# A change to a kernel

A Trainium2 kernel in raw Bass. Each change is traced through the code before it is run; then its result is given, and at the end why.

## The inputs

The reference program's inputs, by name, type and shape:

~~~text
x: float32 [128, 64, 384]
adj: int32 [128, 64, 64]
L0_gnn_W1: float32 [384, 384]
L0_gnn_b1: float32 [384]
L0_gnn_W2: float32 [384, 384]
L0_gnn_b2: float32 [384]
L0_gnn_W3: float32 [384, 384]
L0_gnn_b3: float32 [384]
L0_gnn_W4: float32 [384, 384]
L0_gnn_b4: float32 [384]
L1_gnn_E: float32 [80, 128]
L1_gnn_Wadj: float32 [384, 384]
L1_gnn_badj: float32 [384]
L1_gnn_Wrev: float32 [384, 384]
L1_gnn_brev: float32 [384]
L1_gnn_Wself: float32 [384, 384]
L1_gnn_bself: float32 [384]
L1_gnn_Wr: float32 [384, 128]
L1_gnn_br: float32 [384]
L1_gnn_Wrr: float32 [384, 128]
L1_gnn_brr: float32 [384]
~~~

## The kernel

This version passes the check below. Parts that the changes do not touch are left out, as marked.

~~~python
from contextlib import ExitStack
import concourse.bass as bass
from concourse import mybir
F32 = mybir.dt.float32
F32R = mybir.dt.float32r
F16 = mybir.dt.float16
I32 = mybir.dt.int32
ALU = mybir.AluOpType
ACT = mybir.ActivationFunctionType
AX = mybir.AxisListType
P = 128
GRAPHS, N, D = 128, 64, 384
TILES = 4
W = TILES * P
ST = GRAPHS * N // W
C = D // P
R = 128
REL, REL_REV = 1, 41
EPS = 1e-5
H_SCALE = 64.0
F_SCALE = 1024.0
ATT_SCALE = 1.0 / (28.0 * H_SCALE * H_SCALE)
# ... lines 23 to 32 stand in the diff
J_FT, J_AT = 32, 33
J_HT = 36
N_SELF, N_ADJ, N_REV = (1, 2, 7, 10), (3, 5, 8, 11), (4, 6, 9, 12)
class Turn:
    def __init__(self, it, u):
        self.it, self.u = it, u
    def plus(self, n):
        return Turn(self.it, self.u + n)
    @property
    def par(self):
        return self.u % 2
    @property
    def index(self):
        return self.it * 2 + self.u
    def count(self, per, k):
        return self.it * (2 * per) + (self.u * per + k)
    def dma(self, per, k):
        return (self.it + self.u // 2) * (16 * per) + 16 * k
def wait(eng, sem, value):
    if isinstance(value, int) and value <= 0:
        return
    eng.wait_ge(sem, value)
def build(nc, x, adj, w0, b0, E, w1, b1, Wr, br, Wrr, brr, out):
# ... lines 56 to 60 left out
    with ExitStack() as ctx:
        def sb(name, shape, dt=F32):
            return ctx.enter_context(nc.sbuf_tensor(name, shape, dt))
        def sem(name):
            return ctx.enter_context(nc.semaphore(name))
        bank = [ctx.enter_context(nc.psum_tensor(f"bank{i}", [P, 512], F32)) for i in range(8)]
        def ps(job, n=512):
            return bank[job % 8][:, 0:n]
        names = ("G", "W34T", "W3T", "WadjT", "WrevT", "WselfT")
# ... lines 70 to 77 stand in the diff
        b3c = sb("b3c", [P, C])
        b3m = sb("b3m", [P, C, P])
        tb = sb("tb", [P, C])
        bias0 = sb("bias0", [P, D])
        b4bc = sb("b4bc", [P, D])
        rows = sb("rows", [64, D])
        rows_b = sb("rows_b", [64, D])
        rows_r = sb("rows_r", [64, D], F32R)
        rank = sb("rank", [64, D], F32R)
        id32 = sb("id32", [P, P])
        id16 = sb("id16", [P, P], F16)
        minus_half = sb("minus_half", [P, TILES])
        xin = sb("xin", [P, 2, TILES, D])
        x1 = sb("x1", [P, 2, TILES, D])
        h = sb("h", [P, TILES, D])
        h_hi = sb("h_hi", [P, 2, TILES, D], F16)
        h_lo = sb("h_lo", [P, 2, TILES, D], F16)
        h2_hi = sb("h2_hi", [P, TILES, D], F16)
        h2_lo = sb("h2_lo", [P, TILES, D], F16)
        hT = sb("hT", [P, C, W])
        hT_hi = sb("hT_hi", [P, C, W], F32R)
        hT_lo = sb("hT_lo", [P, C, W], F32R)
        tT = sb("tT", [P, C, W])
# ... lines 101 to 108 left out
        adj_i = sb("adj_i", [P, 2, TILES, N], I32)
        mask = sb("mask", [P, 2 * TILES, N])
        neg = sb("neg", [P, 2 * TILES, N])
        edges = sb("edges", [P, TILES, N])
        adj_b = sb("adj_b", [P, 2, TILES, 2 * P], F16)
        deg = sb("deg", [P, 2, TILES])
        ind = sb("ind", [P, 2, TILES])
        noedge = sb("noedge", [P, TILES])
        degc = sb("degc", [P, 2, TILES])
        rdeg = sb("rdeg", [P, 2, TILES])
# ... lines 119 to 124 stand in the diff
        esum = sb("esum", [P, 2 * TILES])
        rsum = sb("rsum", [P, 2 * TILES])
        rsd = sb("rsd", [P, TILES])
        z = sb("z", [P, TILES, N])
        zx = sb("zx", [P, TILES, N])
        zm = sb("zm", [P, TILES, N])
# ... lines 131 to 134 left out
        AT = sb("AT", [P, TILES, P])
        fa_hi = sb("fa_hi", [P, TILES, 2 * P], F16)
        fa_lo = sb("fa_lo", [P, TILES, 2 * P], F16)
        x1_flat = x1[:].rearrange("p a t d -> p (a t d)")
# ... lines 139 to 146 stand in the diff
        w_in = [sem(f"w_in{i}") for i in range(5)]
        c_in = sem("c_in")
        ident_ready, consts_ready, zeros_ready = sem("ident_ready"), sem("consts_ready"), sem("zeros_ready")
        prep_dve, prep_full, prep_hi, prep_lo = sem("prep_dve"), sem("prep_full"), sem("prep_hi"), sem("prep_lo")
        yz_full = sem("yz_full")
        hT_full = sem("hT_full")
        t_full = sem("t_full")
# ... lines 154 to 156 left out
        att_full = sem("att_full")
# ... lines 158 to 165 left out
        s_tT = sem("s_tT")
        s_h2 = sem("s_h2")
        s_h2_hi = sem("s_h2_hi")
        s_adjT = sem("s_adjT")
# ... lines 170 to 175 stand in the diff
        s_h_hi = sem("s_h_hi")
        s_fT_hi = sem("s_fT_hi")
        s_AT = sem("s_AT")
        s_af_hi = sem("s_af_hi")
        v_yz_lo = sem("v_yz_lo")
        v_hT_lo = sem("v_hT_lo")
        v_x1 = sem("v_x1")
# ... lines 183 to 191 left out
        v_a = sem("v_a")
# ... lines 193 to 203 left out
        g_xb = sem("g_xb")
        g_rstd = sem("g_rstd")
        g_rstd0 = sem("g_rstd0")
        g_h_lo = sem("g_h_lo")
# ... lines 208 to 215 stand in the diff
            body(Turn(0, 1))
            with eng.Fori(1, ST // 2 - 1) as it:
                body(Turn(it, 0))
                body(Turn(it, 1))
            body(Turn(ST // 2 - 1, 0))
            last(Turn(ST // 2 - 1, 1))
# ... lines 222 to 224 left out
        def _(sp):
            def load(t):
                sp.dma_start(xin[:, t.par], x_v[t.index]).then_inc(x_in[t.par], 16)
            def load_adj(t):
# ... lines 229 to 242 stand in the diff
            sp.dma_start(W2n, natural(Wrev)).then_inc(w_in[3], 16)
            sp.wait_ge(prep_full, FULL["W3T"] + 2)
            sp.dma_start(W3n, natural(Wself)).then_inc(w_in[4], 16)
            def turn(t):
                if not is_last(t, 2):
                    sp.wait_ge(g_xb, t.count(4, 4))
                    load(t.plus(2))
                    sp.wait_ge(v_adj, t.count(7, 7))
                    load_adj(t.plus(2))
                for i in range(TILES):
                    wait(sp, v_out, t.count(4, i + 1))
                    sp.dma_start(out_v[t.index][:, i], x1[:, t.par, i]).then_inc(out_sent[t.par], 16)
            turns(sp, turn, turn)
            for par in range(2):
                sp.wait_ge(out_sent[par], 16 * TILES * ST // 2)
        @block.gpsimd
        def _(pool):
            nc.gpsimd.memset(id32[:], 0.0).then_inc(zeros_ready, 1)
# ... lines 261 to 265 left out
            nc.gpsimd.memset(minus_half[:], -0.5).then_inc(consts_ready, 1)
            nc.gpsimd.memset(relL[:], 0.0).then_inc(consts_ready, 1)
            nc.gpsimd.memset(rows_b[:], 0.0).then_inc(consts_ready, 1)
            for m in (adj_b, Fn, An):
                nc.gpsimd.memset(m[:], 0.0).then_inc(consts_ready, 1)
# ... lines 271 to 277 left out
            def norm0(t):
                wait(pool, s_h_hi, t.count(4, 0))
                rstd_of(t, (v_ve0, t.count(1, 1)), g_rstd0, 0, slice(0, TILES))
                wait(pool, yz_full, t.count(6, -6))
                for i in range(TILES):
                    pool.wait_ge(s_h_hi, t.count(4, i + 1))
                    nc.gpsimd.tensor_tensor(h_lo[:, t.par, i], h[:, i], h_hi[:, t.par, i],
                                            ALU.subtract).then_inc(g_h_lo, 1)
            def add_bias(t):
                wait(pool, out_sent[t.par], t.dma(4, 0))
                pool.wait_ge(x_in[t.par], t.dma(1, 1))
                for i in range(TILES):
                    nc.gpsimd.tensor_tensor(x1[:, t.par, i], xin[:, t.par, i], bias0[:], ALU.add).then_inc(g_xb, 1)
            def join_hT(t):
                for c in range(C):
                    pool.wait_ge(v_hT_lo, t.count(3, c + 1))
                    wait(pool, att_full, t.count(1, 0))
                    nc.gpsimd.tensor_tensor(hT[:, c], hT_hi[:, c].bitcast(F32), hT_lo[:, c].bitcast(F32),
                                            ALU.add).then_inc(g_hT, 1)
            def turn(t):
                if not is_last(t, 1):
                    join_hT(t.plus(1))
                    add_bias(t.plus(1))
                for i in range(TILES):
                    rstd_of(t, (v_ve, t.count(4, i + 1)), g_rstd, 1, slice(i, i + 1))
                if not is_last(t, 2):
# ... lines 304 to 323 stand in the diff
            act.dma_start(b4bc[:], row(b0[3]).broadcast_to([P, D])).then_inc(c_in, 16)
            act.dma_start(relE[:, 0:1], E[REL:REL + 1, :].rearrange("a r -> r a"), allow_slow_non_contiguous=True).then_inc(c_in, 16)
# ... lines 326 to 335 stand in the diff
                for i in range(TILES):
                    act.wait_ge(s_h, t.count(4, i + 1))
                    nc.scalar.activation(h_hi[:, t.par, i], h[:, i], ACT.Copy).then_inc(s_h_hi, 1)
            def copy_hT(t):
                for c in range(C):
                    act.wait_ge(hT_full, t.count(3, c + 1))
# ... lines 342 to 348 stand in the diff
                nc.scalar.activation(adj_b[:, t.par, :, 0:P],
                                     bank[J_ADJT % 8][:].bitcast(F16)[:, 0:W].rearrange("p (t i) -> p t i", t=TILES),
                                     ACT.Copy).then_inc(s_adjT, 1)
            def copy_drow(t):
                act.wait_ge(drow_full, t.count(1, 1))
                nc.scalar.activation(drow[:, t.par], bank[J_ADJT % 8][0:64].bitcast(F16)[:, W:2 * W],
                                     ACT.Copy).then_inc(s_drow, 1)
            def norm1(t, i):
                act.wait_ge(v_nmr, t.count(4, i + 1))
                if i == 0 and not is_last(t, 1):
                    wait(act, g_h_lo, t.plus(1).count(4, 4))
                nc.scalar.activation(h[:, i], x1[:, t.par, i], ACT.Relu, bias=nmr[:, 1, i:i + 1],
# ... lines 361 to 369 stand in the diff
                act.wait_ge(fT_full, t.count(1, 1))
                nc.scalar.activation(fa_hi[:, :, 0:P], ps(J_FT).rearrange("p (t i) -> p t i", t=TILES),
                                     ACT.Copy, scale=F_SCALE).then_inc(s_fT_hi, 1)
                act.wait_ge(aT_full, t.count(1, 1))
                nc.scalar.activation(AT[:], ps(J_AT).rearrange("p (t i) -> p t i", t=TILES),
                                     ACT.Copy).then_inc(s_AT, 1)
            def copy_af(t):
                act.wait_ge(af_full, t.count(1, 1))
                nc.scalar.activation(fa_hi[:, :, P:2 * P], ps(J_AT).rearrange("p (t i) -> p t i", t=TILES),
                                     ACT.Copy, scale=F_SCALE).then_inc(s_af_hi, 1)
            def pair(job):
                return bank[job % 8][:].rearrange("p (t i) -> p t i", t=2)
            def turn(t):
                n = t.plus(1)
                more = not is_last(t, 1)
                for k in range(2 * C):
                    act.wait_ge(yz_full, t.count(6, k + 1))
# ... lines 387 to 394 stand in the diff
                    copy_adjT(n)
# ... lines 396 to 401 stand in the diff
                    nc.scalar.activation(yz_hi[:, k % C, 2 * (k // C):2 * (k // C) + 2], pair(J_AGG[k]),
# ... lines 403 to 415 stand in the diff
                    copy_fT(n)
                    copy_af(n)
# ... lines 418 to 435 stand in the diff
            turns(act, turn, turn)
        @block.vector
        def _(dve):
            def norm0_stats(t):
                dve.wait_ge(x_in[t.par], t.dma(1, 1))
                for i in range(TILES):
                    nc.vector.bn_stats(st6[:, 0, i], xin[:, t.par, i]).then_inc(v_st0, 1)
                dve.wait_ge(v_st0, t.count(4, 4))
                nc.vector.memset(spacer[:], 0.0)
                for i in range(TILES):
                    nc.vector.bn_aggr(mv[:, 0, i], st6[:, 0, i]).then_inc(v_mv0, 1)
                dve.wait_ge(v_mv0, t.count(4, 4))
                wait(dve, g_rstd0, t.count(1, 0))
                nc.vector.tensor_scalar(ve[:, 0], mv[:, 0, :, 1], EPS, H_SCALE ** -2, ALU.add,
                                        ALU.mult).then_inc(v_ve0, 1)
            def norm0_shift(t):
                dve.wait_ge(g_rstd0, t.count(1, 1))
                wait(dve, s_h, t.count(4, 0))
                nc.vector.scalar_tensor_tensor(out=nmr[:, 0], in0=mv[:, 0, :, 0], scalar=-1.0, in1=rstd[:, 0],
                                               op0=ALU.mult, op1=ALU.mult).then_inc(v_nmr0, 1)
            def split_hT(t, c):
                dve.wait_ge(s_hT_hi, t.count(3, c + 1))
                nc.vector.tensor_tensor(hT_lo[:, c], ps(J_HT + c), hT_hi[:, c].bitcast(F32),
                                        ALU.subtract).then_inc(v_hT_lo, 1)
            def masks(t):
                adj_f = mask[:, 0:TILES]
                dve.wait_ge(adj_in[t.par], t.dma(1, 1))
                nc.vector.tensor_copy(adj_f, adj_i[:, t.par]).then_inc(v_adj, 1)
                dve.wait_ge(v_adj, t.count(7, 1))
                nc.vector.tensor_scalar(mask[:, TILES:], adj_f, -1.0, 1.0, ALU.mult, ALU.add).then_inc(v_adj, 1)
                nc.vector.tensor_scalar(neg[:, 0:TILES], adj_f, -1.0, BIG, ALU.add, ALU.mult).then_inc(v_adj, 1)
                nc.vector.tensor_scalar(neg[:, TILES:], adj_f, -BIG, None, ALU.mult).then_inc(v_adj, 1)
                nc.vector.tensor_reduce(deg[:, 0], adj_f, AX.X, ALU.add).then_inc(v_adj, 1)
                if isinstance(t.it, int) and t.index == 0:
                    dve.wait_ge(consts_ready, 8)
                for g in range(2):
                    r = slice(g * N, (g + 1) * N)
                    nc.vector.tensor_copy(adj_b[r, t.par, :, P + g * N:P + (g + 1) * N],
                                          mask[r, 0:TILES]).then_inc(v_adj, 1)
            def degrees(t):
# ... lines 476 to 493 left out
                nc.vector.tensor_scalar(rdeg_h[:, t.par], rdeg[:], 1.0 / H_SCALE, None, ALU.mult).then_inc(v_dcol, 1)
                nc.vector.tensor_tensor(edges[:], mask[:, 0:TILES],
                                        noedge[:].unsqueeze(2).broadcast_to([P, TILES, N]),
                                        ALU.add).then_inc(v_dcol, 1)
            def residual0(t, i):
                dve.wait_ge(x1_full, t.count(4, i + 1))
                dve.wait_ge(g_xb, t.count(4, i + 1))
                nc.vector.tensor_tensor(x1[:, t.par, i], ps(J_X1[i], D),
                                        x1[:, t.par, i], ALU.add).then_inc(v_x1, 1)
                dve.wait_ge(v_x1, t.count(4, i + 1))
# ... lines 504 to 508 left out
                nc.vector.tensor_scalar(ve[:, 1, i:i + 1], mv[:, 1, i, 1:2], EPS, H_SCALE ** -2, ALU.add,
                                        ALU.mult).then_inc(v_ve, 1)
            def norm1_shift(t, i):
                dve.wait_ge(g_rstd, t.count(4, i + 1))
                nc.vector.scalar_tensor_tensor(out=nmr[:, 1, i:i + 1], in0=mv[:, 1, i, 0:1], scalar=-1.0,
                                               in1=rstd[:, 1, i:i + 1], op0=ALU.mult, op1=ALU.mult).then_inc(v_nmr, 1)
# ... lines 515 to 533 stand in the diff
                                        ALU.subtract).then_inc(v_a, 1)
            def weights(t):
                dve.wait_ge(s_exp, t.count(1, 1))
                nc.vector.tensor_reduce(esum[:], e[:], AX.X, ALU.add).then_inc(v_f, 1)
                dve.wait_ge(v_f, t.count(8, 2))
                nc.vector.reciprocal(rsum[:], esum[:]).then_inc(v_f, 1)
                dve.wait_ge(v_f, t.count(8, 3))
                nc.vector.tensor_tensor(rsd[:], rsum[:, 0:TILES], rdeg[:, 0], ALU.mult).then_inc(v_f, 1)
                dve.wait_ge(v_f, t.count(8, 4))
                nc.vector.tensor_tensor(z[:], e[:, 0:TILES], rsd[:].unsqueeze(2).broadcast_to([P, TILES, N]),
                                        ALU.mult).then_inc(v_f, 1)
                for g in range(2):
                    r = slice(g * N, (g + 1) * N)
                    last = nc.vector.tensor_tensor(An[r, :, r], e[r, TILES:],
                                                   rsum[r, TILES:].unsqueeze(2).broadcast_to([N, TILES, N]),
                                                   ALU.mult)
                last.then_inc(v_An, 1)
            def fusion(t):
                dve.wait_ge(s_zexp, t.count(1, 1))
                nc.vector.tensor_tensor(zm[:], zx[:], edges[:], ALU.mult).then_inc(v_f, 1)
                dve.wait_ge(v_f, t.count(8, 6))
                nc.vector.tensor_reduce(fsum[:], zm[:], AX.X, ALU.add).then_inc(v_f, 1)
                dve.wait_ge(v_f, t.count(8, 7))
                nc.vector.reciprocal(frec[:], fsum[:]).then_inc(v_f, 1)
                dve.wait_ge(v_f, t.count(8, 8))
                for g in range(2):
                    r = slice(g * N, (g + 1) * N)
                    last = nc.vector.tensor_tensor(Fn[r, :, r], zm[r],
                                                   frec[r].unsqueeze(2).broadcast_to([N, TILES, N]), ALU.mult)
                last.then_inc(v_Fn, 1)
# ... lines 564 to 589 left out
            def split_yz(t, k):
                dve.wait_ge(s_yz_hi, t.count(6, k + 1))
                part = slice(2 * (k % 2), 2 * (k % 2) + 2)
# ... lines 593 to 596 left out
            def split_agg(t, k):
                dve.wait_ge(s_agg_hi, t.count(6, k + 1))
                part = slice(2 * (k // C), 2 * (k // C) + 2)
                nc.vector.tensor_tensor(yz_lo[:, k % C, part], bank[J_AGG[k] % 8][:].rearrange("p (t i) -> p t i", t=2),
                                        yz_hi[:, k % C, part].bitcast(F32), ALU.subtract).then_inc(v_agg_lo, 1)
# ... lines 602 to 605 left out
            def turn(t):
                n, m = t.plus(1), t.plus(2)
                more, more2 = not is_last(t, 1), not is_last(t, 2)
                for k in range(2 * C):
                    split_yz(t, k)
                if more:
                    masks(n)
# ... lines 613 to 617 left out
                if more:
                    degrees(n)
                split_h2(t, 1)
                residual0(t, 2)
                norm1_shift(t, 2)
# ... lines 623 to 630 stand in the diff
                for c in range(C):
                    split_h2T(t, c)
                for k in range(C, 2 * C):
                    split_agg(t, k)
                if more:
                    shift_scores(n)
                if more2:
                    norm0_stats(m)
                if more:
                    weights(n)
                result(t, 0)
                if more:
                    fusion(n)
                if more2:
                    norm0_shift(m)
# ... lines 646 to 656 left out
                if more2:
                    split_hT(m, 1)
                    split_hT(m, 2)
            first = Turn(0, 0)
            norm0_stats(first)
            norm0_shift(first)
            dve.wait_ge(c_in, 16 * 18)
            dve.wait_ge(consts_ready, 8)
            nc.vector.tensor_copy(b3m[:], b3c[:].unsqueeze(2).broadcast_to([P, C, P])).then_inc(prep_dve, 1)
            for k in range(2):
                nc.vector.tensor_copy(relL[:, k, k:k + LO + 1:LO],
                                      relE[:, k:k + 1].broadcast_to([P, 2])).then_inc(prep_dve, 1)
            def split_weight(name):
                for c in range(C):
                    dve.wait_ge(prep_hi, names.index(name) * C + c + 1)
                    nc.vector.tensor_tensor(w_lo[name][:, c], prep_bank(name, c), w_hi[name][:, c].bitcast(F32),
# ... lines 673 to 679 stand in the diff
            split_weight("W34T")
# ... lines 681 to 694 stand in the diff
            nc.vector.tensor_copy(rows_r[:], rows[:]).then_inc(prep_dve, 1)
            nc.vector.tensor_copy(rank[0:LO], rows[0:LO]).then_inc(prep_dve, 1)
# ... lines 697 to 714 stand in the diff
                split_hT(Turn(0, 1), c)
            turns(dve, turn, turn)
        @block.tensor
        def _(pe):
            def chunk(c):
                return slice(c * P, (c + 1) * P)
            def group(to, products):
                for k, (lhsT, rhs) in enumerate(products):
                    last = nc.tensor.matmul(to, lhsT, rhs, start=(k == 0), stop=(k == len(products) - 1))
                return last
            def three(l_hi, l_lo, r_hi, r_lo):
                return [(l_hi, r_hi), (l_hi, r_lo), (l_lo, r_hi)]
            def hT_job(t):
                pe.wait_ge(s_h, t.count(4, 4))
                for c in range(C):
                    for i in range(TILES):
                        last = nc.tensor.transpose(ps(J_HT + c)[:, chunk(i)], h[:, i, chunk(c)], id32[:])
                    last.then_inc(hT_full, 1)
# ... lines 733 to 743 stand in the diff
                for i in range(TILES):
                    last = nc.tensor.transpose(to[:, chunk(i)], adj_b[:, t.par, i, P:2 * P], id16[:])
                last.then_inc(adjT_full, 1)
            def drow_job(t):
                pe.wait_ge(v_dcol, t.count(11, 11))
                pe.wait_ge(s_adjT, t.count(1, 1))
                to = bank[J_ADJT % 8][:].bitcast(F16)
                for i in range(TILES):
                    last = nc.tensor.transpose(to[:, W + i * P:W + (i + 1) * P],
                                               dcol[:, i].rearrange("p a b -> p (a b)"), id16[:])
                last.then_inc(drow_full, 1)
            def att_job(t):
                pe.wait_ge(s_tT, t.count(3, 3))
                pe.wait_ge(g_hT, t.count(3, 3))
                for i in range(TILES):
                    last = group(ps(J_ATT)[:, chunk(i)], [(tT[:, c, chunk(i)], hT[:, c, chunk(i)]) for c in range(C)])
                last.then_inc(att_full, 1)
            def fT_job(t):
                pe.wait_ge(v_Fn, t.count(1, 1))
                for i in range(TILES):
                    last = nc.tensor.transpose(ps(J_FT)[:, chunk(i)], Fn[:, i], id32[:])
                last.then_inc(fT_full, 1)
                for i in range(TILES):
                    last = nc.tensor.transpose(ps(J_AT)[:, chunk(i)], An[:, i], id32[:])
                last.then_inc(aT_full, 1)
            def af_job(t):
                pe.wait_ge(s_AT, t.count(1, 1))
                for i in range(TILES):
                    last = group(ps(J_AT)[:, chunk(i)], [(Fn[:, i], AT[:, i])])
# ... lines 773 to 789 left out
            def yz_job(t, k):
                for half in range(2):
                    i, c = 2 * (k % 2) + half, k // 2
                    last = group(ps(J_YZ + k)[:, half * 2 * P:(half + 1) * 2 * P],
                                 three(h_hi[:, t.par, i, chunk(c)], h_lo[:, t.par, i, chunk(c)],
                                       fa_hi[:, i], fa_lo[:, i]))
                last.then_inc(yz_full, 1)
            def agg_job(t, k):
                for half in range(2):
                    i, c = 2 * (k // C) + half, k % C
                    last = group(ps(J_AGG[k])[:, half * 2 * P:(half + 1) * 2 * P],
                                 [(h2_hi[:, i, chunk(c)], adj_b[:, t.par, i]),
                                  (h2_lo[:, i, chunk(c)], adj_b[:, t.par, i])])
                last.then_inc(agg_full, 1)
            def turn(t):
                n, m = t.plus(1), t.plus(2)
                more, more2 = not is_last(t, 1), not is_last(t, 2)
                pe.wait_ge(v_fT_lo, t.count(1, 1))
                pe.wait_ge(v_af_lo, t.count(1, 1))
                pe.wait_ge(g_h_lo, t.count(4, 4))
                for k in range(2 * C):
                    if k == 2:
                        wait(pe, v_out, t.count(4, 0))
                    if k >= 4 and more:
# ... lines 814 to 821 stand in the diff
                if more:
                    adjT_job(n)
# ... lines 824 to 837 stand in the diff
                    pe.wait_ge(s_h2, t.count(4, i + 1))
                    for c in range(C):
                        last = nc.tensor.transpose(ps(J_H2T + c)[:, chunk(i)], h[:, i, chunk(c)], id32[:])
                        if i == TILES - 1:
# ... lines 842 to 847 stand in the diff
                pe.wait_ge(s_drow, t.count(1, 1))
                pe.wait_ge(v_h2T_lo, t.count(3, 3))
                pe.wait_ge(v_agg_lo, t.count(6, 3))
# ... lines 851 to 862 left out
                if more:
# ... lines 864 to 866 left out
                if more:
                    af_job(n)
                pe.wait_ge(v_out, t.count(4, 3))
                if more2:
                    hT_job(m)
                rev_job(3)
            def transposed(name, natural_w):
                for c in range(C):
# ... lines 875 to 924 stand in the diff
          "L0_gnn_b4", "L1_gnn_E", "L1_gnn_Wadj", "L1_gnn_badj", "L1_gnn_Wrev", "L1_gnn_brev", "L1_gnn_Wself",
          "L1_gnn_bself", "L1_gnn_Wr", "L1_gnn_br", "L1_gnn_Wrr", "L1_gnn_brr")
def kernel(**inputs):
# ... lines 928 to 936 left out
    out = nc.dram_tensor("out", (GRAPHS, N, D), F32, kind="ExternalOutput").ap()
# ... lines 938 to 944 left out
~~~

## The check

Each version is built for the chip and then run in the instruction-level simulator with its race detector on. The run must end, and the outputs must be finite and agree with the reference within bounds. A version can fail by a data race, a semaphore race, a deadlock, NaN or inf, wrong values, a read of memory that it has not written, or a refusal by the build. The simulator fills memory that was never written with NaN and refuses most reads of bytes that still belong to an earlier tile. The race detector takes semaphore waits and drains, with what follows from them, as order. Queue order serves between TensorE's matmuls and transposes, except in the row-tile case below; on another engine it does not order a compute instruction's write after an earlier compute instruction's read, whatever the distance. It also counts as data races, when nothing orders them, two engines on one PSUM bank and 32-partition quadrant, reads included; two matmuls from different row tiles of one tiling mode into one bank and quadrant; and two Pool instructions in which different Q7 cores both read or both write the same 16 partitions, the cores being counted from each operand's start partition. A wait on an engine's compute instruction covers its earlier compute instructions. Most reads of SBUF or PSUM bytes last written under another tensor's name are refused, padding included.

## Change 1, to the kernel above

~~~diff
--- before.py
+++ after.py
@@ -23,10 +23,10 @@
 BIG = 1e9 / ATT_SCALE
 LO = 32
 J_YZ = 0
-J_T = 6
-J_X1 = (9, 10, 12, 13)
-J_ADJT = 11
-J_ATT = 8
+J_T = (6, 7, 13)
+J_X1 = (8, 9, 11, 12)
+J_ADJT = 10
+J_ATT = 13
 J_AGG = (14, 15, 16, 20, 21, 22)
 J_H2T = 17
 J_SELF, J_ADJ, J_REV = (23, 24, 29, 34), (25, 27, 30, 35), (26, 28, 31, 39)
@@ -70,8 +70,6 @@
         w_hi = {k: sb(k + "_hi", [P, C, D], F32R) for k in names}
         w_lo = {k: sb(k + "_lo", [P, C, D], F32R) for k in names}
         W4T = sb("W4T", [P, C, D])
-        WrTs = sb("WrTs", [P, 2, D])
-        WrN = sb("WrN", [P, 2, C, R])
         relE = sb("relE", [P, 2])
         relL = sb("relL", [P, 2, 64])
         b1c = sb("b1c", [P, C])
@@ -119,6 +117,7 @@
         rdeg_h = sb("rdeg_h", [P, 2, 2, TILES])
         dcol = sb("dcol", [P, TILES, 4, 32], F16)
         drow = sb("drow", [64, 2, W], F32R)
+        sc = sb("sc", [P, TILES, N])
         a = sb("a", [P, 2 * TILES, N])
         e = sb("e", [P, 2 * TILES, N])
         amax = sb("amax", [P, 2 * TILES])
@@ -139,8 +138,10 @@
         def staged(flat, at=0):
             return flat[:, at:at + C * D].rearrange("p (c d) -> p c d", c=C)
         W1n, W2n = staged(x1_flat, 0), staged(x1_flat, C * D)
-        W3n = staged(tT[:].rearrange("p c w -> p (c w)"))
-        W4n = staged(hT[:].rearrange("p c w -> p (c w)"))
+        W3n = sb("W3n", [P, C, D])[:]
+        W4n = staged(xin[:, 1].rearrange("p t d -> p (t d)"))
+        WrTs = x1_flat[:, 2 * C * D:2 * C * D + 2 * D].rearrange("p (k d) -> p k d", k=2)
+        WrN = h2_hi[:].rearrange("p t d -> p (t d)").bitcast(F32).rearrange("p (k c r) -> p k c r", k=2, c=C)
         x_in = [sem("x_in0"), sem("x_in1")]
         adj_in = [sem("adj_in0"), sem("adj_in1")]
         out_sent = [sem("out_sent0"), sem("out_sent1")]
@@ -170,6 +171,7 @@
         s_drow = sem("s_drow")
         s_h2T_hi = sem("s_h2T_hi")
         s_agg_hi = sem("s_agg_hi")
+        s_sc = sem("s_sc")
         s_exp = sem("s_exp")
         s_zexp = sem("s_zexp")
         s_h = sem("s_h")
@@ -208,8 +210,11 @@
         g_hT = sem("g_hT")
         FULL = {"G": 1, "b1W2": 4, "W4T": 5, "W34T": 8, "bias": 11, "W3T": 12, "WrT": 15, "WrrT": 16,
                 "WadjT": 17, "rows": 20, "WrevT": 21, "WselfT": 24}
-        def prep_bank(name, c):
-            return bank[(4 if name in ("W3T", "WrevT", "W4T") else 0) + c][:, 0:D]
+        PREP_BANK = {"G": (0, 1, 2), "b1W2": (3,), "W4T": (0, 1, 3), "W34T": (0, 1, 4), "bias": (3,),
+                     "W3T": (6, 7, 0), "WrT": (1,), "WrrT": (4,), "WadjT": (3, 6, 7), "rows": (0,),
+                     "WrevT": (1, 4, 2), "WselfT": (3, 6, 7)}
+        def prep_bank(name, c=0, n=D):
+            return bank[PREP_BANK[name][c]][:, 0:n]
         block = ctx.enter_context(nc.Block())
         def turns(eng, body, last):
             body(Turn(0, 0))
@@ -229,14 +234,15 @@
                 sp.dma_start(adj_i[:, t.par], adj_v[t.index]).then_inc(adj_in[t.par], 16)
             def natural(w):
                 return w.rearrange("(c p) d -> p c d", p=P)
-            load(Turn(0, 0))
             sp.dma_start(W1n, natural(W1)).then_inc(w_in[0], 16)
             sp.dma_start(W2n, natural(W2)).then_inc(w_in[0], 16)
+            load(Turn(0, 0))
             load_adj(Turn(0, 0))
             sp.dma_start(W4n, natural(W4)).then_inc(w_in[1], 16)
             sp.dma_start(W3n, natural(W3)).then_inc(w_in[1], 16)
+            load_adj(Turn(0, 1))
+            sp.wait_ge(prep_full, FULL["W4T"] + 2)
             load(Turn(0, 1))
-            load_adj(Turn(0, 1))
             sp.wait_ge(prep_full, 3)
             sp.dma_start(W1n, natural(Wadj)).then_inc(w_in[2], 16)
             sp.wait_ge(prep_full, 4)
@@ -304,20 +310,16 @@
                     norm0(t.plus(2))
             pool.wait_ge(consts_ready, 1)
             norm0(Turn(0, 0))
+            join_hT(Turn(0, 0))
+            norm0(Turn(0, 1))
             pool.wait_ge(prep_full, FULL["WrevT"] + 2)
             pool.wait_ge(prep_dve, 9)
-            join_hT(Turn(0, 0))
-            norm0(Turn(0, 1))
             add_bias(Turn(0, 0))
             turns(pool, turn, turn)
         @block.scalar
         def _(act):
             def row(v):
                 return v.rearrange("(a d) -> a d", a=1)
-            for part in (0, LO):
-                act.wait_ge(consts_ready, 3)
-                for k, v in enumerate((br, brr, b1[0], b1[1], b1[2])):
-                    act.dma_start(rows_b[part + k:part + k + 1, :], row(v)).then_inc(c_in, 16)
             act.dma_start(b1c[:], b0[0].rearrange("(c p) -> p c", p=P), allow_slow_non_contiguous=True).then_inc(c_in, 16)
             act.dma_start(b3c[:], b0[2].rearrange("(c p) -> p c", p=P), allow_slow_non_contiguous=True).then_inc(c_in, 16)
             act.dma_start(bias0[:], row(b0[2]).broadcast_to([P, D])).then_inc(c_in, 16)
@@ -326,10 +328,15 @@
             act.dma_start(relE[:, 1:2], E[REL_REV:REL_REV + 1, :].rearrange("a r -> r a"), allow_slow_non_contiguous=True).then_inc(c_in, 16)
             act.dma_start(WrN[:, 0], Wr.rearrange("(c p) r -> p c r", p=P)).then_inc(c_in, 16)
             act.dma_start(WrN[:, 1], Wrr.rearrange("(c p) r -> p c r", p=P)).then_inc(c_in, 16)
+            for part in (0, LO):
+                act.wait_ge(consts_ready, 3)
+                for k, v in enumerate((br, brr, b1[0], b1[1], b1[2])):
+                    act.dma_start(rows_b[part + k:part + k + 1, :], row(v)).then_inc(c_in, 16)
             def norm0(t):
                 act.wait_ge(x_in[t.par], t.dma(1, 1))
                 act.wait_ge(v_nmr0, t.count(1, 1))
                 wait(act, v_h2_lo, t.count(4, -4))
+                wait(act, g_h_lo, t.count(4, 0))
                 for i in range(TILES):
                     nc.scalar.activation(h[:, i], xin[:, t.par, i], ACT.Relu, bias=nmr[:, 0, i:i + 1],
                                          scale=rstd[:, 0, i:i + 1]).then_inc(s_h, 1)
@@ -342,7 +349,7 @@
                     nc.scalar.activation(hT_hi[:, c], ps(J_HT + c), ACT.Copy).then_inc(s_hT_hi, 1)
             def copy_tT(t, c):
                 act.wait_ge(t_full, t.count(3, c + 1))
-                nc.scalar.activation(tT[:, c], ps(J_T + c), ACT.Identity,
+                nc.scalar.activation(tT[:, c], ps(J_T[c]), ACT.Identity,
                                      bias=tb[:, c:c + 1]).then_inc(s_tT, 1)
             def copy_adjT(t):
                 act.wait_ge(v_dcol, t.count(11, 1))
@@ -361,9 +368,17 @@
                                      scale=rstd[:, 1, i:i + 1]).then_inc(s_h2, 1)
                 act.wait_ge(s_h2, t.count(4, i + 1))
                 nc.scalar.activation(h2_hi[:, i], h[:, i], ACT.Copy).then_inc(s_h2_hi, 1)
-            def exps(t):
-                act.wait_ge(v_a, t.count(4, 4))
+            def copy_scores(t):
+                act.wait_ge(att_full, t.count(1, 1))
+                for g in range(2):
+                    r = slice(g * N, (g + 1) * N)
+                    last = nc.scalar.activation(sc[r], bank[J_ATT % 8][r].rearrange("p (t j) -> p t j", t=TILES)[:, :, r],
+                                                ACT.Copy)
+                last.then_inc(s_sc, 1)
+            def exp_scores(t):
+                act.wait_ge(v_a, t.count(3, 3))
                 nc.scalar.activation(e[:], a[:], ACT.Exp, scale=ATT_SCALE).then_inc(s_exp, 1)
+            def exp_fusion(t):
                 act.wait_ge(v_f, t.count(8, 5))
                 nc.scalar.activation(zx[:], z[:], ACT.Exp).then_inc(s_zexp, 1)
             def copy_fT(t):
@@ -387,8 +402,8 @@
                     nc.scalar.activation(yz_hi[:, k // 2, 2 * (k % 2):2 * (k % 2) + 2], pair(J_YZ + k), ACT.Copy,
                                          scale=1.0 / (H_SCALE * F_SCALE)).then_inc(s_yz_hi, 1)
                 if more:
-                    for c in range(C):
-                        copy_tT(n, c)
+                    copy_tT(n, 0)
+                    copy_tT(n, 1)
                 norm1(t, 0)
                 norm1(t, 1)
                 if more:
@@ -396,6 +411,7 @@
                 norm1(t, 2)
                 if more:
                     copy_drow(n)
+                    copy_tT(n, 2)
                 norm1(t, 3)
                 def copy_agg(k):
                     act.wait_ge(agg_full, t.count(6, k + 1))
@@ -403,13 +419,16 @@
                                          ACT.Copy).then_inc(s_agg_hi, 1)
                 for k in range(C):
                     copy_agg(k)
+                if more:
+                    copy_scores(n)
                 for c in range(C):
                     act.wait_ge(h2T_full, t.count(3, c + 1))
                     nc.scalar.activation(hT_hi[:, c], ps(J_H2T + c), ACT.Copy).then_inc(s_h2T_hi, 1)
                 for k in range(C, 2 * C):
                     copy_agg(k)
                 if more:
-                    exps(n)
+                    exp_scores(n)
+                    exp_fusion(n)
                 if not is_last(t, 2):
                     norm0(t.plus(2))
                 if more:
@@ -418,18 +437,27 @@
                 if not is_last(t, 2):
                     copy_hT(t.plus(2))
             norm0(Turn(0, 0))
-            for name, c in [(k, c) for k in names for c in range(C)]:
-                act.wait_ge(prep_full, FULL[name] + c)
-                nc.scalar.activation(w_hi[name][:, c], prep_bank(name, c),
-                                     ACT.Copy).then_inc(prep_hi, 1)
+            def copy_weight(name):
+                for c in range(C):
+                    act.wait_ge(prep_full, FULL[name] + c)
+                    nc.scalar.activation(w_hi[name][:, c], prep_bank(name, c), ACT.Copy).then_inc(prep_hi, 1)
             first = Turn(0, 0)
+            copy_weight("G")
             copy_hT(first)
+            act.wait_ge(prep_dve, 4)
             for c in range(C):
                 copy_tT(first, c)
+            copy_weight("W34T")
             copy_adjT(first)
+            copy_weight("W3T")
             copy_drow(first)
-            exps(first)
+            copy_scores(first)
+            copy_weight("WadjT")
+            exp_scores(first)
+            copy_weight("WrevT")
+            exp_fusion(first)
             norm0(Turn(0, 1))
+            copy_weight("WselfT")
             copy_fT(first)
             copy_af(first)
             copy_hT(Turn(0, 1))
@@ -515,19 +543,14 @@
             def split_h2(t, i):
                 dve.wait_ge(s_h2_hi, t.count(4, i + 1))
                 nc.vector.tensor_tensor(h2_lo[:, i], h[:, i], h2_hi[:, i], ALU.subtract).then_inc(v_h2_lo, 1)
-            def read_scores(t):
-                dve.wait_ge(att_full, t.count(1, 1))
-                for g in range(2):
-                    r = slice(g * N, (g + 1) * N)
-                    att = bank[J_ATT % 8][r].rearrange("p (t j) -> p t j", t=TILES)[:, :, r]
-                    nc.vector.tensor_tensor(a[r].rearrange("p (m t) j -> p m t j", m=2),
-                                            att.unsqueeze(1).broadcast_to([N, 2, TILES, N]),
-                                            mask[r].rearrange("p (m t) j -> p m t j", m=2),
-                                            ALU.mult).then_inc(v_a, 1)
             def shift_scores(t):
-                dve.wait_ge(v_a, t.count(4, 2))
+                dve.wait_ge(s_sc, t.count(1, 1))
+                nc.vector.tensor_tensor(a[:].rearrange("p (m t) j -> p m t j", m=2),
+                                        sc[:].unsqueeze(1).broadcast_to([P, 2, TILES, N]),
+                                        mask[:].rearrange("p (m t) j -> p m t j", m=2), ALU.mult).then_inc(v_a, 1)
+                dve.wait_ge(v_a, t.count(3, 1))
                 nc.vector.tensor_tensor(a[:], a[:], neg[:], ALU.add).then_inc(v_a, 1)
-                dve.wait_ge(v_a, t.count(4, 3))
+                dve.wait_ge(v_a, t.count(3, 2))
                 nc.vector.tensor_reduce(amax[:], a[:], AX.X, ALU.max).then_inc(v_f, 1)
                 dve.wait_ge(v_f, t.count(8, 1))
                 nc.vector.tensor_tensor(a[:], a[:], amax[:].unsqueeze(2).broadcast_to([P, 2 * TILES, N]),
@@ -623,8 +646,6 @@
                 residual0(t, 3)
                 split_h2(t, 2)
                 norm1_shift(t, 3)
-                if more:
-                    read_scores(n)
                 split_h2(t, 3)
                 for k in range(C):
                     split_agg(t, k)
@@ -673,7 +694,10 @@
                                             ALU.subtract).then_inc(prep_lo, 1)
             split_weight("G")
             dve.wait_ge(prep_full, FULL["b1W2"])
-            nc.vector.tensor_scalar(tb[:], bank[3][:, 0:C], H_SCALE, None, ALU.mult).then_inc(prep_dve, 1)
+            nc.vector.tensor_scalar(tb[:], prep_bank("b1W2", n=C), H_SCALE, None, ALU.mult).then_inc(prep_dve, 1)
+            masks(first)
+            for c in range(C):
+                split_hT(first, c)
             for c in range(C):
                 dve.wait_ge(prep_full, FULL["W4T"] + c)
                 nc.vector.tensor_copy(W4T[:, c], prep_bank("W4T", c)).then_inc(prep_dve, 1)
@@ -681,14 +705,18 @@
             nc.vector.tensor_tensor(bias0[:], bias0[:], b4bc[:], ALU.add).then_inc(prep_dve, 1)
             dve.wait_ge(prep_full, FULL["bias"])
             dve.wait_ge(prep_dve, 8)
-            nc.vector.tensor_tensor(bias0[:], bank[3][:, 0:D], bias0[:], ALU.add).then_inc(prep_dve, 1)
+            nc.vector.tensor_tensor(bias0[:], prep_bank("bias"), bias0[:], ALU.add).then_inc(prep_dve, 1)
+            degrees(first)
             split_weight("W3T")
-            for k, b in enumerate((7, 3)):
-                dve.wait_ge(prep_full, FULL["WrT"] + k)
-                nc.vector.tensor_copy(WrTs[:, k], bank[b][:, 0:D]).then_inc(prep_dve, 1)
+            for k, w in enumerate(("WrT", "WrrT")):
+                dve.wait_ge(prep_full, FULL[w])
+                nc.vector.tensor_copy(WrTs[:, k], prep_bank(w)).then_inc(prep_dve, 1)
+            norm0_stats(Turn(0, 1))
+            shift_scores(first)
             split_weight("WadjT")
+            weights(first)
             dve.wait_ge(prep_full, FULL["rows"])
-            nc.vector.tensor_tensor(rows[:], bank[7][0:64, 0:D], rows_b[:], ALU.add).then_inc(prep_dve, 1)
+            nc.vector.tensor_tensor(rows[:], prep_bank("rows")[0:64], rows_b[:], ALU.add).then_inc(prep_dve, 1)
             dve.wait_ge(prep_dve, 12)
             nc.vector.tensor_scalar(rows[:], rows[:], H_SCALE, None, ALU.mult).then_inc(prep_dve, 1)
             dve.wait_ge(prep_dve, 13)
@@ -697,18 +725,10 @@
             dve.wait_ge(prep_dve, 14)
             nc.vector.tensor_tensor(rank[LO:64], rows[LO:64], rows_r[LO:64].bitcast(F32),
                                     ALU.subtract).then_inc(prep_dve, 1)
+            norm0_shift(Turn(0, 1))
             split_weight("WrevT")
+            fusion(first)
             split_weight("WselfT")
-            masks(first)
-            for c in range(C):
-                split_hT(first, c)
-            degrees(first)
-            read_scores(first)
-            shift_scores(first)
-            weights(first)
-            norm0_stats(Turn(0, 1))
-            norm0_shift(Turn(0, 1))
-            fusion(first)
             split_fa(first, J_FT, s_fT_hi, slice(0, P), v_fT_lo)
             split_fa(first, J_AT, s_af_hi, slice(P, 2 * P), v_af_lo)
             for c in range(C):
@@ -733,11 +753,9 @@
             def t_job(t, c):
                 if c == 0:
                     pe.wait_ge(v_hT_lo, t.count(3, 3))
-                if c == 2:
-                    wait(pe, v_yz_lo, t.count(6, -5))
                 g = [three(w_hi["G"][:, d, chunk(c)], w_lo["G"][:, d, chunk(c)], hT_hi[:, d], hT_lo[:, d])
                      for d in range(C)]
-                group(ps(J_T + c), sum(g, [])).then_inc(t_full, 1)
+                group(ps(J_T[c]), sum(g, [])).then_inc(t_full, 1)
             def adjT_job(t):
                 pe.wait_ge(v_adj, t.count(7, 7))
                 to = bank[J_ADJT % 8][:].bitcast(F16)
@@ -814,8 +832,8 @@
                         pe.wait_ge(v_hT_lo, n.count(3, k - 3))
                     yz_job(t, k)
                 if more:
-                    for c in range(C):
-                        t_job(n, c)
+                    t_job(n, 0)
+                    t_job(n, 1)
                 pe.wait_ge(v_yz_lo, t.count(6, 6))
                 x1_job(t, 0)
                 x1_job(t, 1)
@@ -824,14 +842,14 @@
                 x1_job(t, 2)
                 x1_job(t, 3)
                 if more:
+                    t_job(n, 2)
                     drow_job(n)
-                    att_job(n)
                 pe.wait_ge(s_adjT, t.count(1, 1))
                 pe.wait_ge(v_h2_lo, t.count(4, 2))
                 for k in range(C):
-                    if k == 2 and more:
-                        pe.wait_ge(v_a, n.count(4, 2))
                     agg_job(t, k)
+                if more:
+                    att_job(n)
                 if more:
                     pe.wait_ge(s_drow, n.count(1, 1))
                 for i in range(TILES):
@@ -842,6 +860,8 @@
                             last.then_inc(h2T_full, 1)
                 pe.wait_ge(v_h2_lo, t.count(4, 4))
                 for k in range(C, 2 * C):
+                    if k == 4 and more:
+                        pe.wait_ge(s_sc, n.count(1, 1))
                     if k == 5:
                         pe.wait_ge(v_agg_lo, t.count(6, 1))
                     agg_job(t, k)
@@ -875,50 +895,54 @@
                     for o in range(C):
                         last = nc.tensor.transpose(prep_bank(name, c)[:, chunk(o)], natural_w[:, o, chunk(c)], id32[:])
                     last.then_inc(prep_full, 1)
+            first = Turn(0, 0)
             pe.wait_ge(ident_ready, 2)
             pe.wait_ge(w_in[0], 32)
             for c in range(C):
                 group(prep_bank("G", c), [(W1n[:, o, chunk(c)], W2n[:, o]) for o in range(C)]).then_inc(prep_full, 1)
             pe.wait_ge(c_in, 16 * 18)
             for c in range(C):
-                last = group(bank[3][:, c:c + 1], [(W2n[:, o, chunk(c)], b1c[:, o:o + 1]) for o in range(C)])
+                last = group(prep_bank("b1W2", n=C)[:, c:c + 1],
+                             [(W2n[:, o, chunk(c)], b1c[:, o:o + 1]) for o in range(C)])
             last.then_inc(prep_full, 1)
+            hT_job(first)
             pe.wait_ge(w_in[1], 32)
+            pe.wait_ge(prep_lo, 3)
+            pe.wait_ge(prep_dve, 4)
             transposed("W4T", W4n)
+            for c in range(C):
+                t_job(first, c)
             pe.wait_ge(prep_dve, 7)
-            pe.wait_ge(prep_lo, 3)
             for c in range(C):
                 group(prep_bank("W34T", c), [(W3n[:, o, chunk(c)], W4T[:, o]) for o in range(C)]).then_inc(prep_full, 1)
-            group(bank[3][:, 0:D], [(b3m[:, o], W4T[:, o]) for o in range(C)]).then_inc(prep_full, 1)
+            group(prep_bank("bias"), [(b3m[:, o], W4T[:, o]) for o in range(C)]).then_inc(prep_full, 1)
+            adjT_job(first)
+            pe.wait_ge(s_tT, 2)
+            pe.wait_ge(prep_lo, 6)
             transposed("W3T", W3n)
-            for k, b in enumerate((7, 3)):
-                if k == 1:
-                    pe.wait_ge(prep_dve, 9)
+            for k, w in enumerate(("WrT", "WrrT")):
                 for o in range(C):
-                    last = nc.tensor.transpose(bank[b][:, chunk(o)], WrN[:, k, o], id32[:])
+                    last = nc.tensor.transpose(prep_bank(w)[:, chunk(o)], WrN[:, k, o], id32[:])
                 last.then_inc(prep_full, 1)
+            drow_job(first)
+            att_job(first)
             pe.wait_ge(w_in[2], 16)
-            pe.wait_ge(prep_lo, 6)
+            pe.wait_ge(prep_dve, 9)
+            pe.wait_ge(prep_lo, 9)
             transposed("WadjT", W1n)
             pe.wait_ge(prep_dve, 11)
-            group(bank[7][0:64, 0:D], [(relL[:, k], WrTs[:, k]) for k in range(2)]).then_inc(prep_full, 1)
+            group(prep_bank("rows")[0:64], [(relL[:, k], WrTs[:, k]) for k in range(2)]).then_inc(prep_full, 1)
             pe.wait_ge(w_in[3], 16)
-            pe.wait_ge(prep_lo, 9)
+            pe.wait_ge(s_drow, 1)
             transposed("WrevT", W2n)
             pe.wait_ge(w_in[4], 16)
             pe.wait_ge(prep_lo, 12)
             transposed("WselfT", W3n)
-            first = Turn(0, 0)
-            pe.wait_ge(prep_lo, 18)
             pe.wait_ge(prep_dve, 16)
-            hT_job(first)
-            for c in range(C):
-                t_job(first, c)
-            adjT_job(first)
-            drow_job(first)
-            att_job(first)
+            pe.wait_ge(prep_lo, 15)
             fT_job(first)
             af_job(first)
+            pe.wait_ge(prep_lo, 18)
             hT_job(Turn(0, 1))
             turns(pe, turn, turn)
 INPUTS = ("x", "adj", "L0_gnn_W1", "L0_gnn_b1", "L0_gnn_W2", "L0_gnn_b2", "L0_gnn_W3", "L0_gnn_b3", "L0_gnn_W4",
~~~

### Trace

1. The diff, hunk by hunk.
- Job constants: `J_T` = (6,7,13), banks 6,7,5. `J_X1` = (8,9,11,12), banks 0,1,3,4. `J_ADJT` = 10, bank 2. `J_ATT` = 13, bank 5.
- `WrTs` and `WrN` buffers are dropped; `sc` and a `W3n` buffer appear. `W4n` lies in `xin[:,1]`, `WrTs` in the x1 tail, `WrN` in `h2_hi`. `s_sc` is new.
- `PREP_BANK` table; SP load order, with `load(Turn(0,1))` behind prep_full 7.
- Pool: `join_hT(first)` and `norm0(Turn(0,1))` come before the prep wait.
- ACT: row DMAs go later, `norm0` gains a g_h_lo wait, `copy_scores` is new, the exps are split, and `copy_tT(n,2)` goes later.
- DVE: `read_scores` is gone and `shift_scores` reads `sc`; v_a is now 3 per turn. First-turn work is interleaved with prep.
- PE: the t_job wait on v_yz_lo is gone, t_job 2 and att_job move, the v_a wait is replaced by s_sc, and prep is interleaved.

2. Sizes. Does each view fit its host? `x1_flat` has 3072 elements, and WrTs takes 2304..3071. `h2_hi` has 1536 F16 = 768 F32 = 2·3·128. W4n takes 1152 of 1536. Per partition, 6144 bytes leave and 4608+1024 arrive, so space shrinks by 512 bytes.

3. Are the aliases overwritten too early? W4n is read by W4T (prep_full 5..7), and SP waits for 5+2=7 before loading x. WrTs is read by "rows" (20), and the pool waits for 23 before any `add_bias`. WrN is read by prep_full 15 and 16, and ACT has waited for 17 and more before it writes `h2_hi`. W3n is reloaded after 14, the end of W3T. c_in: 8+10 = 18 DMAs, which matches `16 * 18`.

4. Prep banks, in PE order.
- G uses 0,1,2, b1W2 uses 3, and hT uses 4,5,6.
- W4T uses 0,1,3 after prep_lo 3 and prep_dve 4 (tb read).
- t_job uses 6,7,5 after v_hT_lo 3.
- W34T uses 0,1,4 after prep_dve 7; bias uses 3; adjT uses 2, whose G part was split.
- W3T uses 6,7,0 after s_tT 2 and prep_lo 6. WrT uses 1 and WrrT uses 4.
- drow uses 2; att uses 5 after s_tT 3.
- WadjT uses 3,6,7 after prep_dve 9 and prep_lo 9. rows uses 0.
- WrevT uses 1,4,2 after prep_dve 11 and s_drow 1. WselfT uses 3,6,7 after prep_lo 12.
- fT uses 0 and aT uses 1, after prep_dve 16 and prep_lo 15.
- hT(0,1) uses 4,5,6 after prep_lo 18; bank 5's scores were read before v_Fn 1.
Every reuse has a wait behind the last reader.

5. Can prep deadlock? SP's wait for 7 needs w_in[1], issued earlier, and `hT_job(first)` needs s_h 4 from x issued earlier. DVE `degrees` needs adjT, which PE issues before W3T; its own lines 476 to 493 are left out. ACT goes W34T, adjT, W3T, drow, scores, WadjT, the same order in which PE supplies them. `fusion(first)` precedes split WselfT, and PE issues WselfT before fT with only prep_lo 12 needed. `norm0(Turn(0,1))` on ACT needs v_nmr0 2, which DVE gives before WrevT's split. No cycle is visible.

6. v_a: multiply 1, add 2, subtract 3; the waits are `count(3,1)`, `count(3,2)` and `count(3,3)`. `sc` is rewritten by ACT only after it waited for v_a 3 of the turn before. `a` is rewritten after `weights` waited for s_exp. `h`, rewritten in norm0(0,1), is guarded by g_h_lo 4 and by ACT's earlier hT_full wait. The operands are legal: ACT reads PSUM and DVE reads two SBUF inputs that both start at partition 0.

7. Steady turn, banks. yz uses 0..5; t_job(n,0/1) use 6,7; x1 0/1 use 0,1 after v_yz_lo 6; adjT(n) uses 2; x1 2/3 use 3,4; t_job(n,2) uses 5, free by the same v_yz_lo wait, so dropping the `c == 2` wait does no harm. agg 0..2 use 6,7,0: drow_job's s_adjT(n) covers copy_tT 0 and 1, which ACT does earlier, and v_h2_lo 2 covers residual 0 on bank 0. att uses 5 after s_tT 3. agg 4 on bank 5 waits for s_sc.

8. h2T uses banks 17,18,19, that is 1,2,3. Bank 3 now holds x1 tile 2 (`J_X1[2]` = 11). Who orders DVE's read `ps(J_X1[2], D)` before the transposes? In DVE's printed order `split_h2(t, 1)` is followed by `residual0(t, 2)`, so `pe.wait_ge(v_h2_lo, t.count(4, 2))` stops one step short of that read. With `more` true, `pe.wait_ge(s_drow, n.count(1, 1))` helps: ACT does copy_drow after norm1(t,2), which waits for v_nmr 3, after residual 2. Middle turns are ordered.

9. The last turn, t.index 15, has `more` false. Then PE runs x1_job 0..3, waits for s_adjT(t) and v_h2_lo 62, runs agg 0..2, skips att_job and the s_drow wait, and enters the h2T loop. At i=0 it waits for s_h2 61 only. It then writes `ps(J_H2T + 2)[:, chunk(0)]`, bank 3, columns 0..127, all partitions. DVE reads bank 3 columns 0..383 in `residual0(t, 2)`, after v_h2_lo reached 62 and x1_full reached 63. Neither s_h2 61 nor v_h2_lo 62 follows from that read. The first PE wait that does is s_h2 63, at i=2, two trips too late. The old jobs put tile 2 on bank 4 and left bank 3 to adjT, unused in the last turn.

10. Could something else order it? agg_job has no waits, and the lines from `x1_job(t, 2)` to the loop are all printed. `x1_job`'s body is left out, but it would have to wait in job 3 for tile 2's residual, which nothing printed suggests. The Trainium skill's page "PSUM — Partial Sum Buffer" says software must guard PSUM by bank and quadrant, since two engines there at once collide. Bank 4 (tile 3) is safe: agg 3 follows v_h2_lo 64.

11. Weighing. Prep and the steady turns close. The last turn leaves a PE write and a DVE read of bank 3 unordered, with the same bytes in columns 0..127. An order-based detector reports this on any schedule. The forecast is a data race in the final turn.

Verdict before the run: it fails with a data race (chance of passing: 6 in 100).

### Result

The version failed with a data race.

~~~text
PsumBankConflict: PSUM bank conflict (core 0): PE WRITE(bank3) and the earlier DVE READ(bank3) both use PSUM bank 3, partitions 0-31, and nothing orders them: the earlier instruction is DVE instruction #1664 and engine PE is only synchronized with DVE instructions through #1663.
Prior Instruction I-2646 : DVE TensorTensor wait:S[g_xb]>=63 out=[dt.float32@x1_set+2304:[[3072, 128], [1, 384]]] in=[dt.float32@bank3_set:[[512, 128], [1, 384]], dt.float32@x1_set+2304:[[3072, 128], [1, 384]]] op=AluOpType.add  update:S[v_x1]++1
Current Instruction I-4915 :  PE Matmult out=[dt.float32@bank3_set:[[512, 128], [1, 128]]] in=[dt.float32@id32_set:[[128, 128], [1, 128]], dt.float32@h_set+256:[[1536, 128], [1, 128]]] start_tensor_calc=True stop_tensor_calc=True is_transpose=True tile_size=(128, 128) tile_position=(0, 0) 
~~~

## Trying a fix

Step 9 found this fault: `S[g_xb]>=63` marks `residual0(t, 2)` in turn 15, whose bank 3 read I-2646 is DVE #1664. PE's transpose I-4915 is ordered only through #1663. PE must wait for that read's own `v_x1` increment before the h2T loop, whatever `more` is.

~~~diff
--- before.py
+++ after.py
@@ -853,4 +853,5 @@
                 if more:
                     pe.wait_ge(s_drow, n.count(1, 1))
+                pe.wait_ge(v_x1, t.count(4, 3))
                 for i in range(TILES):
                     pe.wait_ge(s_h2, t.count(4, i + 1))
~~~

In turn 15 the wait is for `v_x1` 63, which `residual0(t, 2)` itself raises. The next increment follows DVE's own wait for 63, so the count is not racy. PE has already issued every x1 job and `adjT_job(n)`, so no cycle is visible. Other bank reuses in the last turn have printed waits, apart from jobs in left-out lines 851 to 862 and 864 to 866. A fault hidden in the final turn's tail is the main remaining risk. Chance of passing: 93 in 100.

The patched version passed the check.

The run confirms that no fault remains for the simulator; the patched version was not run on a chip. The patch cures the fault. In the last turn it gives up overlap of tile 0 and 1 transposes with `residual0(t, 2)`; in earlier turns `s_drow` already gave that order. The cause's "must wait for that read's own `v_x1` increment" is too strong: `v_h2_lo` or `s_h2` at `t.count(4, 3)` would also cover the read. The wait could also stand inside the loop, before the first transpose into bank 3 (`c == 2` at `i == 0`); the transposes into banks 1 and 2 do not need it.

## Why change 1 failed

The deciding rule stands in the check and in the Trainium skill's PSUM page: two engines on one bank and quadrant need an order. Before the change bank 3 held no x1 tile, and tiles 0 and 1, on banks 1 and 2, were covered by `v_h2_lo`. By that page a chip does not arbitrate: an overlap raises `PSUM_COLLISION`, and a transpose landing first replaces columns 0..127 of the x1 sum. Harm is possible there (not run).

The trace in hindsight. The forecast before the first run was right. Step 9 decided it, and step 8 had explained why middle turns are ordered.

One detail is false. Step 5 says "PE issues WselfT before fT with only prep_lo 12 needed", but `pe.wait_ge(w_in[4], 16)` stands there too. It is harmless, since SP's last wait before it reloads W3n is for prep_full 14, which PE has already supplied.

Step 10 rested on `x1_job`'s left-out body, guessing that it holds no wait for tile 2's residual. The message settles that doubt: nothing orders the pair. Step 5 also left `degrees` partly unseen; the patched version's pass shows no deadlock in the simulator.

To carry over. When job numbers that map to PSUM banks are changed, recheck each bank's last access against the next access by another engine, reads included, in every kind of turn, above all the last, where waits under `if more` vanish. Test whether a semaphore count reaches that earlier access or stops one instruction before it.
